# Selective scan, then a top-1 routed ternary expert feed-forward layer

A Trainium2 kernel in raw Bass, and a series of changes to it. Each change is traced through the code, then its result is given.

The kernel runs 64 scan turns (2 batches, 2 channel halves, 16 states): the scalar engine computes decays, the vector engine scans, GpSimd multiplies by C, and the tensor engine sums the products in PSUM. At 20 of the turns, `pool_turns`, GpSimd also forms the scan input from a B row that the sync queue loads into one of two buffers, at first in `yT` and from turn 52 in the halves of `mask_sb`. The 32 expert masks are loaded from sync trip 12 on, and from turn 20 to turn 51 they are transposed and copied into `wT`, whose last experts first hold the zeros that clear the DRAM tensor `xs`. Tokens are then scattered into `xs` by expert, reloaded in tiles, multiplied by expert weights picked at run time, and scattered to the output. Each engine has its own instruction stream, and explicit semaphores order all of them; one semaphore per ring slot counts the DMA loads.

## The inputs

The reference program's inputs, by name, type and shape:

~~~text
L0_attn_x: float32 [2, 1024, 256]
L0_attn_W_xproj: float32 [96, 256]
L0_attn_W_dt: float32 [256, 64]
L0_attn_b_dt: float32 [256]
L0_attn_A_log: float32 [256, 16]
L0_attn_D: float32 [256]
L0_ffn_weight: float32 [256, 256]
L0_ffn_scale: float32 [256]
L0_ffn_expert_masks: float32 [32, 256, 256]
L0_ffn_router_w: float32 [32, 256]
~~~

## The kernel

This version passes the check below. Parts that the changes do not touch are left out, as marked.

~~~python
import concourse.bass as bass
from concourse import mybir
from contextlib import ExitStack
P = 128
B, L, D = 2, 1024, 256
R, N = 64, 16
E = 32
T = B * L
TB = T // P
LB = L // P
DH = D // P
HC = 512
LH = L // HC
M = 64
TILES = 64
SLOTS = TILES * M
BLOCKS = SLOTS // P
QUADS = TILES // 4
LOADS = QUADS // 2
ROW = 2 * D + 2
RING = 4
POOL_STATES = (2, 5, 8, 11, 14)
GROUPS = B * DH
TURNS = GROUPS * N
MASK_FROM = N + 4
SPAN = 2 * D + 2 - D
SKIP = 2 * T
EPS = 1e-5
C_ID, C_TRI, C_ONE, C_RE, C_TILE, C_GO, C_TOK, C_END = 0, 128, 256, 384, 416, 480, 992, 1008
def selective_scan_then_routed_ternary_ffn(nc, x, w_xproj, w_dt, b_dt, a_log, d_skip,
# ... lines 31 to 33 left out
    ALU, ACT, AX = mybir.AluOpType, mybir.ActivationFunctionType, mybir.AxisListType
    xs = nc.dram_tensor("sorted_tokens", (SLOTS, ROW), fp32, kind="Internal").ap()
    bc_rows = nc.dram_tensor("bc_rows", (B, 2 * N, L), fp32, kind="Internal").ap()
    ctx = ExitStack()
    with ctx:
        def sb(name, shape, dt=fp32):
            return ctx.enter_context(nc.sbuf_tensor(name, shape, dt))
        def sem(name):
            return ctx.enter_context(nc.semaphore(name))
# ... lines 43 to 51 left out
        xnT = sb("xnT", [P, DH, T])
        rows = sb("rows", [P, TB, ROW])
        delta_and_u = rows[:, :, :].rearrange("p t c -> p (t c)")
        delta = delta_and_u[:, 0:DH * T].rearrange("p (h l) -> p h l", h=DH)
# ... lines 56 to 83 left out
        dA = sb("dA", [P, RING, L])
        xs_sb = sb("xs_sb", [P, 4, 4, ROW])
        h_and_prod = xs_sb[:, :, :, :].rearrange("p s t c -> p (s t c)")
        h = h_and_prod[:, 0:RING * L].rearrange("p (a l) -> p a l", a=RING)
# ... lines 88 to 91 left out
        mask_upper = mask_sb[:, :, :, :].bitcast(bf16).rearrange("p j h (i w) -> p j h i w", w=2)[:, :, :, :, 1]
        wT = sb("wT", [P, E, DH, D], fp16)
        flat = "p a l -> p (a l)"
        before = prod[:, :, :].rearrange(flat)
        wx_nat = before[0:96, 1024:1024 + D]
        wd_nat = before[:, 1536:1536 + DH * R].rearrange("p (h r) -> p h r", h=DH)
        early = wT[:, :, :, :].rearrange("p e h o -> p (e h o)").bitcast(fp32)
        zb = early[:, 0:4 * HC].rearrange("p (q c) -> p q c", q=4)
        soft = early[:, 4 * HC:8 * HC].rearrange("p (q c) -> p q c", q=4)
        bc_rest = early[:, 8 * HC:10 * HC].rearrange("p (c n) -> p c n", c=LH)
        bc_mid = early[:, 10 * HC:11 * HC].bitcast(bf16).rearrange("p (c n) -> p c n", c=LH)
        bc_low = early[:, 11 * HC:12 * HC].bitcast(bf16).rearrange("p (c n) -> p c n", c=LH)
        w_neg, w_pos = (early[:, n * HC:(n + 1) * HC].rearrange("p (h i) -> p h i", h=DH) for n in range(12, 14))
        after = dA[:, :, :].rearrange(flat)
        diff, ex, cand, where = (after[:, n * TB * E:(n + 1) * TB * E].rearrange("p (t e) -> p t e", t=TB)
                                 for n in range(4))
        upto = cand.rearrange("p t e -> p (t e)")
        past = after[0:TILES, 4 * TB * E:4 * TB * E + E]
        xsT = xn[:, :, :].rearrange("p t d -> p (t d)")[:, 0:2 * 2 * 4 * 3 * M // 2].bitcast(fp16).rearrange(
            "p (j b q t) -> p j b q t", j=2, b=2, q=4)
        xsT_tiles = xsT.rearrange("p j b q (s t) -> p j (b q) s t", t=M)
        y_sb = cb[:, 0:2, :].rearrange("p j (q t d) -> p (j q) t d", t=2, d=D)
        high_low = rows[:, :, 0:D].bitcast(fp16)
        x1 = rows[:, :, SPAN:SPAN + D]
        top_w, token = rows[:, :, SPAN - 2], rows[:, :, SPAN - 1]
        mx = sb("mx", [P, TB])
        se = sb("se", [P, TB])
        spare = route[:, 1, L // 2:L]
        first = sb("first", [P, TB])
        oh = spare[:, 0:TB * E // 2].bitcast(bf16).rearrange("p (t e) -> p t e", t=TB)
        cnt, cnt_t, ntile, incl, base = (spare[:, TB * E // 2 + n * E:TB * E // 2 + (n + 1) * E] for n in range(5))
        cnt, cnt_t = cnt.bitcast(i32), cnt_t.bitcast(i32)
        pos_f = sb("pos_f", [P, TB])
        pos = sb("pos", [P, TB], i32)
        te_f = route[0:TILES, 0, L // 2:L // 2 + 1]
        te = sb("te", [1, TILES], i32)
        no_token = sb("no_token", [P, 8])
        to_token = sb("to_token", [P, 8], i32)
        zero = wT[:, E - 4:E, :, :].rearrange("p e h o -> p (e h o)").bitcast(fp32)[:, 0:ROW]
        bank = ctx.enter_context(nc.psum_tensor("bank", [P, 8, HC], fp32))
        yacc = bank[:, 0:2, :].rearrange("p c n -> p (c n)")
        b_ps = [bank[:, 4 - 2 * n:6 - 2 * n, :].rearrange("p c n -> p (c n)") for n in range(2)]
        w_ps = bank[:, 7, :]
        r_ps = bank[:, 6, :]
        rw_ps, rw_mid_ps = r_ps[:, 0:DH * E], r_ps[:, DH * E:2 * DH * E]
        mask_ps = w_ps[:, 0:DH * D // 2].bitcast(bf16)
        s_x = [sem(f"x_loaded{q}") for q in range(4)]
        s_cst = sem("constants_loaded")
        s_early = sem("early_weights_loaded")
        s_alog = sem("a_log_loaded")
        s_late = sem("late_weights_loaded")
        s_mask = [sem(f"mask_loaded{j}") for j in range(4)]
        s_zero = sem("zeros_ready")
        s_zeroed = sem("sorted_zeroed")
        s_cast = sem("constants_cast")
        s_wq = sem("ternary_ready")
        s_wps = sem("weights_transposed")
        s_wsb = sem("weights_evacuated")
        s_w2 = sem("second_layer_weights_evacuated")
        s_amul = sem("a_exp_ready")
        s_a = sem("a_ready")
        s_ve = sem("variance_ready")
        s_lnv = sem("log_variance_ready")
        s_r0 = sem("rstd_guess")
        s_rstd = sem("rstd_ready")
        s_xn = sem("xn_ready")
        s_xnpool = sem("xn_ready_from_gpsimd")
        s_xnps = sem("xn_transposed")
        s_xnsb = sem("xnT_ready")
        s_xd = sem("projected")
        s_low = sem("xd_ready")
        s_bchi = sem("bc_high_ready")
        s_rest = sem("bc_rest_ready")
        s_bcmid = sem("bc_middle_ready")
        s_bclow = sem("bc_low_ready")
        s_bc3 = sem("bc3_ready")
        s_z = sem("z_ready")
# ... lines 169 to 187 left out
        s_sum = sem("product_summed")
        s_mps = sem("mask_transposed")
        s_wt = sem("mask_evacuated")
        s_wm = sem("expert_weights_ready")
# ... lines 192 to 226 left out
        EARLY, LATE = 3, 4
        lanes = slice(R, 96)
        PROMPT = 2
        POOLED = TB - 4
# ... lines 231 to 234 left out
        sign_ps = bank[:, 1, :]
        pool_turns = [k for k in range(TURNS) if k % N in POOL_STATES]
        of_pool = [sum(1 for p in pool_turns if p < k) for k in range(TURNS + 1)]
        of_dve = [k - of_pool[k] for k in range(TURNS + 1)]
        masks_done = MASK_FROM + E
        def b_buffer(k):
            half = of_pool[k] % 2
            if k < masks_done:
                return yT[:, 1, half, :]
            return mask_sb[:, 2 * half:2 * half + 2, :, :].rearrange("p j h i -> p (j h i)")
        ROUTER_AT, CENTRE_AT, SIGNS_AT = MASK_FROM, MASK_FROM + 2, MASK_FROM + 4
        LOGITS_AT = {2 * N + 8 + t: t for t in range(LB)}
        HALF_LOGITS_AT = {3 * N + 8 + t: t for t in range(LB)}
        SOFT_AT = {1: 2, 4: 3, 11: 4, 13: 5, 15: 6, 17: 7}
        DELTA_AT = {2: 2, 5: 3, 12: 4, 14: 5, 16: 6, 18: 7}
        PROJECT_AT = {7: 0, 9: 1}
        HIGH_AT = {8: 0, 10: 1}
        MIDDLE_AT = {11: 0, 13: 1}
        xn_bank = (2, 3, 6, 7)
        block = ctx.enter_context(nc.Block())
        @block.sync
        def _(sp):
            for q in range(4):
                sp.dma_start(x_sb[:, 4 * q:4 * q + 4, :], x_v[:, q // 2, 4 * (q % 2):4 * (q % 2) + 4, :]).then_inc(s_x[q], 16)
            sp.dma_start(w_nat[:, :, :], weight.rearrange("(h p) i -> p h i", p=P)).then_inc(s_late, 16)
            sp.dma_start(rw_nat[:, :], router_w).then_inc(s_late, 16)
            sp.dma_start(dsk[:, :], d_skip.rearrange("(h p) -> p h", p=P),
                         allow_slow_non_contiguous=True).then_inc(s_late, 16)
            sp.dma_start(scale_bc[:, :], scale.partition_broadcast(P)).then_inc(s_late, 16)
            def write_bc(b):
                sp.wait_ge(s_low, LH * (b + 1))
                sp.dma_start(bc_rows[b, :, :], xd[lanes, :]).then_inc(s_dump, 16)
            def load_c(k):
                b, n = k // (DH * N), k % N
                if k >= RING:
                    sp.wait_ge(s_prod, k - RING + 1)
                if k % (DH * N) == 0:
                    sp.wait_ge(s_dump, 16 * (b + 1))
                sp.dma_start(cb[:, k % RING, :], bc_rows[b, N + n, :].partition_broadcast(P)).then_inc(s_c[k % RING], 16)
            def load_b(i):
                k = pool_turns[i]
                b, n = k // (DH * N), k % N
                if i >= 2:
                    sp.wait_ge(s_scan, pool_turns[i - 2] + 1)
                if k >= masks_done:
                    sp.wait_ge(s_mps, E - 2 + 2 * (i % 2))
                sp.dma_start(b_buffer(k), bc_rows[b, n, :].partition_broadcast(P)).then_inc(s_bload[i % 2], 16)
            def load_mask(e):
                if e >= 4:
                    sp.wait_ge(s_mps, e - 3)
                sp.dma_start(mask_sb[:, e % 4, :, :], masks[e:e + 1, :, :].rearrange("e (h p) i -> p (e h) i", p=P)
                             ).then_inc(s_mask[e % 4], 16)
            def write_zeros(blk):
                sp.dma_start(xs[blk * P:(blk + 1) * P, :], zero).then_inc(s_zeroed, 16)
            write_bc(0)
            load_c(0)
            load_c(1)
            if pool_turns:
                sp.wait_ge(s_xnps, 2 * DH * LH)
                load_b(0)
            load_c(2)
            load_c(3)
            if pool_turns:
                load_b(1)
            sp.wait_ge(s_zero, 1)
            for k in range(TURNS):
                for i in range(2, len(pool_turns)):
                    if k == max(pool_turns[i - 2], masks_done - 2 + 2 * (i % 2) if pool_turns[i] >= masks_done else 0):
                        load_b(i)
                if k + RING < TURNS:
                    load_c(k + RING)
                if k < N:
                    write_zeros(2 * k)
                    write_zeros(2 * k + 1)
                if k == N - 4:
                    write_bc(1)
                e = k - MASK_FROM + 8
                if 0 <= e < 4:
                    load_mask(e)
                e = k - MASK_FROM + 3
                if 4 <= e < E:
                    load_mask(e)
            xs_v = xs.rearrange("(g t p) c -> g p t c", t=4, p=P)
            sp.wait_ge(s_scat, 16 * TB)
            for g in range(LOADS):
                if g >= 4:
                    sp.wait_ge(s_tps, 2 * g - 6)
                    sp.wait_ge(s_fin, 4 * g - 12)
                if g == 0:
                    sp.dma_start(xs_sb[:, 0, 0:2, :], xs_v[0, :, 0:2, :]).then_inc(s_xs0, 16)
                    sp.dma_start(xs_sb[:, 0, 2:4, :], xs_v[0, :, 2:4, :]).then_inc(s_xs[0], 16)
                else:
                    sp.dma_start(xs_sb[:, g % 4, :, :], xs_v[g]).then_inc(s_xs[g % 4], 16)
        @block.gpsimd
        def _(pool):
            pool.memset(zero, 0.0).then_inc(s_zero, 1)
            pool.wait_ge(s_late, 16 * LATE)
            pool.wait_ge(s_cst, 16)
            pool.tensor_scalar(w_neg[:, :, :], w_nat[:, :, :], -0.25, None, ALU.is_lt).then_inc(s_sign, 1)
            pool.tensor_scalar(w_pos[:, :, :], w_nat[:, :, :], 0.25, None, ALU.is_gt).then_inc(s_sign, 1)
            pool.wait_ge(s_sign, 2)
            pool.tensor_tensor(w_nat[:, :, :], w_pos[:, :, :], w_neg[:, :, :], ALU.subtract).then_inc(s_wq, 1)
            for dh in range(DH):
                pool.tensor_scalar(diag_d[:, dh, :], ident, dsk[:, dh:dh + 1], None, ALU.mult).then_inc(s_diag, 1)
            pool.wait_ge(s_rstd, 2)
            for t in range(POOLED, TB):
                pool.tensor_scalar(xn[:, t, :], x_sb[:, t, :], mv[:, t, 0:1], rstd[:, t:t + 1],
                                   ALU.subtract, ALU.mult).then_inc(s_xnpool, 1)
            def bx(k):
                i, b, dh = of_pool[k], k // (DH * N), k // N % DH
                pool.wait_ge(s_bload[i % 2], 16 * (i // 2 + 1))
                pool.wait_ge(s_u, 2 if k < N else 4 if k < 2 * N else 8)
                pool.tensor_tensor(b_buffer(k), b_buffer(k), u[:, dh, b * L:(b + 1) * L], ALU.mult).then_inc(s_gbx, 1)
            def product(k):
                j = k % RING
                pool.wait_ge(s_c[j], 16 * (k // RING + 1))
                pool.wait_ge(s_scan, k + 1)
                if k >= RING:
                    pool.wait_ge(s_sum, k - 3)
                pool.tensor_tensor(prod[:, j, :], h[:, j, :], cb[:, j, :], ALU.mult).then_inc(s_prod, 1)
            def bc_subtract_high(c):
                pool.wait_ge(s_bchi, c + 1)
                pool.tensor_tensor(bc_rest[lanes, c, :], xd[lanes, c * HC:(c + 1) * HC], bc3[lanes, L + c * HC:L + (c + 1) * HC],
                                   ALU.subtract).then_inc(s_rest, 1)
                pool.wait_ge(s_rest, c + 1)
            def bc_subtract_middle(c):
                pool.wait_ge(s_bcmid, c + 1)
                pool.tensor_tensor(bc_low[lanes, c, :], bc_rest[lanes, c, :], bc_mid[lanes, c, :], ALU.subtract).then_inc(s_bclow, 1)
                pool.wait_ge(s_bclow, c + 1)
            for k in range(TURNS):
                if k + 2 in pool_turns:
                    bx(k + 2)
                product(k)
                if k in HIGH_AT or k in MIDDLE_AT:
# ... lines 369 to 378 left out
            pool.memset(xsT_tiles[:, :, :, 1, :].rearrange("p j a t -> p (j a) t"), 0.0).then_inc(s_pad, 1)
            pool.wait_ge(s_zeroed, 16 * BLOCKS)
            for t in range(TB):
                if t == 0 or t == PROMPT:
                    pool.wait_ge(s_pos, 1 if t == 0 else 2)
                if t % LB == 0:
                    pool.wait_ge(s_topw, t // LB + 1)
                if t >= LB and t % 4 == 0:
                    pool.wait_ge(s_lov, t // 4 - Q4 // 2 + 1)
                pool.indirect_dma_start(xs, bass.IndirectOffsetOnAxis(ap=pos[:, t:t + 1], axis=0),
                                        rows[:, t, :], None).then_inc(s_scat, 16)
            for q in range(QUADS):
                f = q % 4
                for blk in range(2):
                    pool.wait_ge(s_fin, q * 2 + (blk + 1))
                    pool.indirect_dma_start(out_v, bass.IndirectOffsetOnAxis(ap=to_token[:, 2 * f + blk:2 * f + blk + 1], axis=0),
                                            y_sb[:, f, blk, :], None, bounds_check=T - 1, oob_is_err=False).then_inc(s_out[f], 16)
            for f in range(4):
                pool.wait_ge(s_out[f], 32 * (QUADS // 4))
        @block.scalar
        def _(act):
# ... lines 400 to 406 left out
            def rstd_guess(n, blocks):
                act.wait_ge(s_ve, n)
                act.activation(lnv[:, blocks], ve[:, blocks], ACT.Ln).then_inc(s_lnv, 1)
                act.wait_ge(s_lnv, n)
                act.activation(r0[:, blocks], lnv[:, blocks], ACT.Exp, scale=-0.5).then_inc(s_r0, 1)
            def xnT_out(b, q, src):
                act.wait_ge(s_xnps, DH * LH * b + q + 1)
                dh, c = q % DH, q // DH
                act.activation(xnT[:, dh, b * L + c * HC:b * L + (c + 1) * HC], src, ACT.Copy).then_inc(s_xnsb, 1)
            def low_out(b, c, src):
                act.wait_ge(s_xd, LH * b + c + 1)
                if b:
                    act.wait_ge(s_z, DH * LH)
                    act.wait_ge(s_bc3, LH)
                    act.wait_ge(s_dump, 16)
                act.activation(xd[:, c * HC:(c + 1) * HC], src[0:96, :], ACT.Copy).then_inc(s_low, 1)
            def soft_part(m, src):
                dh = m // 2 % DH
                bias = bdt[:, dh:dh + 1]
                act.wait_ge(s_z, m + 1)
                if m >= 4:
                    act.wait_ge(s_delta, m - 3)
                act.activation(zb[:, m % 4, :], src, ACT.Identity, bias=bias)
                act.activation(soft[:, m % 4, :], src, ACT.Abs, bias=bias).then_inc(s_abs, 1)
                act.wait_ge(s_abs, m + 1)
                act.activation(soft[:, m % 4, :], soft[:, m % 4, :], ACT.Exp, scale=-1.0).then_inc(s_exp, 1)
                act.wait_ge(s_exp, m + 1)
                act.activation(soft[:, m % 4, :], soft[:, m % 4, :], ACT.Ln, bias=1.0).then_inc(s_soft, 1)
            def bc_move(c, part):
                src = (bc_mid, bc_low)[part]
                act.activation(bc3[32 * part:32 * part + 32, L + c * HC:L + (c + 1) * HC], src[lanes, c, :],
                               ACT.Copy).then_inc(s_bc3, 1)
            rstd_guess(1, slice(0, LB))
            wd_ps, wx_ps = bank[0:R, 6, 0:D], bank[:, 6, D:D + DH * 96]
            act.wait_ge(s_wps, 1)
            act.activation(wxT[:, :, :], wx_ps.rearrange("p (h k) -> p h k", h=DH), ACT.Copy).then_inc(s_wsb, 1)
            act.activation(wdT[:, :], wd_ps, ACT.Copy).then_inc(s_wsb, 1)
            for q in range(DH * LH):
                xnT_out(0, q, bank[:, q, :])
            act.wait_ge(s_alog, 16)
            act.activation(a_exp[:, :, :], alog[:, :, :], ACT.Exp).then_inc(s_amul, 1)
            low_out(0, 0, bank[:, 4, :])
            rstd_guess(2, slice(LB, TB))
            low_out(0, 1, bank[:, 5, :])
            for m in range(2):
                soft_part(m, bank[:, m, :])
            for q in range(DH * LH):
                xnT_out(1, q, bank[:, xn_bank[q], :])
            def mask_out(e):
                act.wait_ge(s_mps, e + 1)
                if e == E - 4:
                    act.wait_ge(s_zeroed, 16 * BLOCKS)
                act.activation(wT[:, e, :, :].rearrange("p h o -> p (h o)"), mask_ps, ACT.Copy).then_inc(s_wt, 1)
            def decay(k):
                b, dh, n = k // (DH * N), k // N % DH, k % N
                if k in pool_turns:
                    to = b_ps[k % 2]
                    if k >= 2:
                        act.wait_ge(s_scan, k - 1)
                else:
                    to = dA[:, k % RING, :]
                    if k >= RING:
                        act.wait_ge(s_scan, k - 3)
                act.activation(to, delta[:, dh, b * L:(b + 1) * L], ACT.Exp, scale=a_neg[:, dh, n:n + 1]).then_inc(s_da, 1)
            def y_out(g, c=None):
                act.wait_ge(s_sum, N * (g + 1) if c is None else TURNS + c)
                cols = slice(0, L) if c is None else slice(c * HC, (c + 1) * HC)
                act.activation(yT[:, g // DH, g % DH, cols], yacc[:, cols], ACT.Copy).then_inc(s_yT, 1)
            act.wait_ge(s_a, 1)
            act.wait_ge(s_delta, 2)
            decay(0)
            for k in range(TURNS):
                if k + 1 == N:
                    act.wait_ge(s_delta, 4)
                if k + 1 == 2 * N:
                    act.wait_ge(s_delta, B * DH * LH)
                if k + 1 < TURNS:
                    decay(k + 1)
                if 0 <= k - MASK_FROM < E:
                    mask_out(k - MASK_FROM)
                if k >= N and k % N == 2:
                    y_out(k // N - 1)
                if k in SOFT_AT:
                    soft_part(SOFT_AT[k], w_ps)
                if k in PROJECT_AT:
                    low_out(1, PROJECT_AT[k], w_ps)
                if k in (N + 2, N + 3):
                    if k == N + 2:
                        act.wait_ge(s_bcmid, LH)
                        act.wait_ge(s_bclow, LH)
# ... lines 497 to 512 left out
            def x1_out(r):
                act.wait_ge(s_yps, r + 1)
                act.activation(x1[:, 2 * r:2 * r + 2, :], bank[:, x1_bank[r], :].rearrange("p (t d) -> p t d", d=D),
                               ACT.Copy).then_inc(s_x1, 1)
            def apply(t):
                act.activation(xn[:, t, :], x1[:, t, :], ACT.Identity, scale=rstd[:, t:t + 1],
                               bias=shift[:, t:t + 1]).then_inc(s_xn2, 1)
            def high_part(q):
                act.activation(high_low[:, 4 * q:4 * q + 4, 0:D], xn[:, 4 * q:4 * q + 4, :], ACT.Copy).then_inc(s_hi, 1)
            def exp_of(half):
                t = slice(half * LB, (half + 1) * LB)
                act.wait_ge(s_diffs, half + 1)
                act.activation(ex[:, t, :], diff[:, t, :], ACT.Exp).then_inc(s_ex, 1)
            act.wait_ge(s_bx, of_dve[TURNS])
            if pool_turns:
                act.wait_ge(s_gbx, len(pool_turns))
            for r in range(4):
                x1_out(r)
# ... lines 531 to 556 left out
            def quad_out(q, j, head=False):
                act.wait_ge(s_tps, q + 1)
                if not head:
                    act.wait_ge(s_mm, q - 1)
                act.activation(xsT_tiles[:, j, :, 0::2, :], bank[:, j, :].bitcast(fp16).rearrange("p (a s t) -> p a s t", s=2, t=M),
                               ACT.Copy).then_inc(s_tsb, 1)
# ... lines 563 to 569 left out
        def _(dve):
            step = [0]
            def then_next(ins):
                step[0] += 1
                ins.then_inc(s_dve, 1)
                dve.wait_ge(s_dve, step[0])
            def norm_stats(blocks, src=x_sb, between=None):
                for t in range(blocks.start, blocks.stop):
                    if x_wait and t % 4 == 0:
                        dve.wait_ge(s_x[t // 4], 16)
                    last = dve.bn_stats(st[:, t, :], src[:, t, :])
# ... lines 581 to 589 left out
            def norm_apply(n, blocks, done, src=x_sb, apply=None):
                dve.wait_ge(s_r0, n)
                then_next(dve.tensor_tensor(rr[:, blocks], r0[:, blocks], r0[:, blocks], ALU.mult))
                then_next(dve.tensor_tensor(rt[:, blocks], rr[:, blocks], ve[:, blocks], ALU.mult))
                then_next(dve.tensor_scalar(rr[:, blocks], rt[:, blocks], -0.5, 1.5, ALU.mult, ALU.add))
                dve.tensor_tensor(rstd[:, blocks], rr[:, blocks], r0[:, blocks], ALU.mult).then_inc(s_rstd, 1)
                dve.wait_ge(s_rstd, n)
                for t in range(blocks.start, blocks.stop if apply is None else apply):
                    dve.tensor_scalar(xn[:, t, :], src[:, t, :], mv[:, t, 0:1], rstd[:, t:t + 1],
                                      ALU.subtract, ALU.mult).then_inc(done, 1)
            def bc_parts():
# ... lines 601 to 606 left out
                for n, one in enumerate(steps):
                    for c in range(LH):
                        if n:
                            dve.wait_ge(s_dve, step[0] - 1)
                        else:
                            dve.wait_ge(s_low, c + 1)
                        one(c).then_inc(s_dve, 1)
# ... lines 614 to 617 left out
            def bc_high(c):
                dve.wait_ge(s_low, LH + c + 1)
                dve.tensor_copy(bc3[lanes, L + c * HC:L + (c + 1) * HC], xd[lanes, c * HC:(c + 1) * HC]).then_inc(s_bchi, 1)
            def bc_middle(c):
                dve.wait_ge(s_rest, c + 1)
                dve.tensor_copy(bc_mid[lanes, c, :], bc_rest[lanes, c, :]).then_inc(s_bcmid, 1)
            def delta_u(m):
                b, dh, c = m // 4, m // 2 % DH, m % 2
                cols = slice(b * L + c * HC, b * L + (c + 1) * HC)
                dve.wait_ge(s_soft, m + 1)
                dve.scalar_tensor_tensor(delta[:, dh, cols], zb[:, m % 4, :], 0.0, soft[:, m % 4, :], ALU.max, ALU.add).then_inc(s_delta, 1)
                dve.wait_ge(s_delta, m + 1)
                dve.tensor_tensor(u[:, dh, cols], delta[:, dh, cols], xnT[:, dh, cols], ALU.mult).then_inc(s_u, 1)
# ... lines 631 to 644 left out
            def scan(k):
                b, dh, j = k // (DH * N), k // N % DH, k % RING
                if k in pool_turns:
                    decays, bx = b_ps[k % 2], b_buffer(k)
                    dve.wait_ge(s_gbx, of_pool[k] + 1)
                else:
                    decays, bx = dA[:, j, :], b_ps[k % 2]
                    dve.wait_ge(s_bready, of_dve[k] + 1)
# ... lines 653 to 659 left out
            for k in range(TURNS):
                if k % N == 0 and k:
                    dve.wait_ge(s_u, 4 if k == N else 8)
                scan(k)
                if k in DELTA_AT:
# ... lines 665 to 683 left out
            def rstd_and_shift(half):
                blocks = slice(half * LB, half * LB + LB)
                dve.wait_ge(s_r0, half + 3)
                then_next(dve.tensor_tensor(rr[:, blocks], r0[:, blocks], r0[:, blocks], ALU.mult))
                then_next(dve.tensor_tensor(rt[:, blocks], rr[:, blocks], ve[:, blocks], ALU.mult))
                then_next(dve.tensor_scalar(rr[:, blocks], rt[:, blocks], -0.5, 1.5, ALU.mult, ALU.add))
                dve.tensor_tensor(rstd[:, blocks], rr[:, blocks], r0[:, blocks], ALU.mult).then_inc(s_rstd, 1)
                dve.wait_ge(s_rstd, half + 3)
                dve.scalar_tensor_tensor(shift[:, blocks], mv[:, blocks, 0], -1.0, rstd[:, blocks],
                                         ALU.mult, ALU.mult).then_inc(s_shift, 1)
            from_end = cst[:, C_RE:C_RE + E].unsqueeze(1).to_broadcast([P, LB, E])
            def largest(half):
                t = slice(half * LB, (half + 1) * LB)
                logits = bank[:, logit_bank[half], 0:LB * E].rearrange("p (t e) -> p t e", e=E)
                dve.wait_ge(s_logit, half + 1)
                then_next(dve.tensor_reduce(mx[:, t], logits, AX.X, ALU.max))
                dve.tensor_tensor(diff[:, t, :], logits, mx[:, t].unsqueeze(2).to_broadcast([P, LB, E]), ALU.subtract).then_inc(s_diff, 1)
            def one_hot(half):
                t = slice(half * LB, (half + 1) * LB)
                dve.wait_ge(s_diff, half + 1)
                then_next(dve.scalar_tensor_tensor(cand[:, t, :], diff[:, t, :], 0.0, from_end, ALU.is_equal, ALU.mult))
                then_next(dve.tensor_reduce(first[:, t], cand[:, t, :], AX.X, ALU.max))
                dve.tensor_tensor(oh[:, t, :], from_end, first[:, t].unsqueeze(2).to_broadcast([P, LB, E]), ALU.is_equal).then_inc(s_oh, 1)
            def scaled(half):
                t = slice(half * LB, (half + 1) * LB)
                dve.tensor_tensor(diff[:, t, :], diff[:, t, :], rstd[:, t].unsqueeze(2).to_broadcast([P, LB, E]),
                                  ALU.mult).then_inc(s_diffs, 1)
            def weights(half):
                t = slice(half * LB, (half + 1) * LB)
                dve.wait_ge(s_ex, half + 1)
                then_next(dve.tensor_reduce(se[:, t], ex[:, t, :], AX.X, ALU.add))
                dve.reciprocal(top_w[:, t], se[:, t])
                dve.tensor_copy(token[:, t], cst[:, C_TOK + half * LB:C_TOK + (half + 1) * LB]).then_inc(s_topw, 1)
# ... lines 717 to 760 left out
            for e in range(0, E, 8):
                eight = wT[:, e:e + 8, :, :].rearrange("p e h o -> p e (h o)")
                signs = sign_ps if e < E // 2 else wqT[:, :, :].rearrange("p h o -> p (h o)")
                dve.tensor_tensor(eight, eight, signs.unsqueeze(1).to_broadcast([P, 8, DH * D]), ALU.mult).then_inc(s_wm, 1)
            def finish(q, s, times, sent=None):
                f, rows_of = s % 4, xs_sb[:, s // 2, 2 * (s % 2):2 * (s % 2) + 2, :]
                here = slice(2 * f, 2 * f + 2)
                dve.wait_ge(s_xs0 if s == 0 and sent is None else s_xs[s // 2], times)
                if sent is not None:
                    dve.wait_ge(s_out[f], sent)
                dve.tensor_scalar(no_token[:, here], rows_of[:, :, SPAN - 1], 0.0, float(SKIP), ALU.is_equal, ALU.mult).then_inc(s_none, 1)
                dve.wait_ge(s_mm, q + 1)
                dve.tensor_tensor(y_sb[:, f, :, :], bank[:, 2 + f, :].rearrange("p (t d) -> p t d", t=2),
                                  scale_bc[:, :].unsqueeze(1).to_broadcast([P, 2, D]), ALU.mult).then_inc(s_ysb, 1)
                dve.wait_ge(s_none, q + 1)
                dve.scalar_tensor_tensor(to_token[:, here], no_token[:, here], -1.0, rows_of[:, :, SPAN - 1],
                                         ALU.add, ALU.add).then_inc(s_to, 1)
                dve.wait_ge(s_ysb, q + 1)
                dve.wait_ge(s_to, q + 1)
                for blk in range(2):
                    dve.scalar_tensor_tensor(y_sb[:, f, blk, :], y_sb[:, f, blk, :], rows_of[:, blk, SPAN - 2:SPAN - 1],
                                             rows_of[:, blk, SPAN:SPAN + D], ALU.mult, ALU.add).then_inc(s_fin, 1)
            for s in range(8):
                finish(s, s, 16, sent=32 if s >= 4 else None)
            with dve.Fori(1, QUADS // 8) as i:
                for s in range(8):
                    finish(i * 8 + s, s, i * 16 + 16, sent=i * 64 + 32 * (s // 4))
        @block.tensor
        def _(pe):
# ... lines 790 to 797 left out
            def turn_xn(b, q, dst):
                dh, c = q % DH, q // DH
                for t in range(4):
                    blk = b * LB + 4 * c + t
                    if blk < POOLED:
                        pe.wait_ge(s_xn, blk + 1)
                    else:
                        pe.wait_ge(s_xnpool, blk - POOLED + 1)
                    mm = pe.transpose(dst[:, t * P:(t + 1) * P], xn[:, blk, dh * P:(dh + 1) * P], ident)
                mm.then_inc(s_xnps, 1)
            def project(b, c, dst):
                cols = slice(b * L + c * HC, b * L + (c + 1) * HC)
                pe.wait_ge(s_xnsb, DH * LH * b + DH * (c + 1))
                for dh in range(DH):
                    mm = pe.matmul(dst[0:96, :], wxT[:, dh, :], xnT[:, dh, cols], start=(dh == 0), stop=(dh == DH - 1))
                mm.then_inc(s_xd, 1)
            def delta_in(m, dst):
                b, dh, c = m // 4, m // 2 % DH, m % 2
                pe.wait_ge(s_low, LH * b + c + 1)
                pe.matmul(dst, wdT[:, dh * P:(dh + 1) * P], xd[0:R, c * HC:(c + 1) * HC], start=True, stop=True).then_inc(s_z, 1)
# ... lines 818 to 825 left out
            def prepare(k):
                if k in SOFT_AT:
                    m = SOFT_AT[k]
                    pe.wait_ge(s_abs, m)
                    pe.wait_ge(s_low, LH if m < 4 else B * LH)
                    delta_in(m, w_ps)
                if k in PROJECT_AT:
                    c = PROJECT_AT[k]
                    pe.wait_ge(s_abs, 4)
                    pe.wait_ge(s_low, LH + c)
                    project(1, c, w_ps)
# ... lines 837 to 839 left out
            def b_rows(k):
                b, n = k // (DH * N), k % N
                if k >= 2:
                    pe.wait_ge(s_scan, k - 1)
                for c in range(LH):
                    cols = slice(b * L + c * HC, b * L + (c + 1) * HC)
                    mm = pe.matmul(b_ps[k % 2][:, c * HC:(c + 1) * HC], pick[:, n:n + 1].to_broadcast([96, P]),
                                   bc3[:, cols], start=True, stop=True)
                mm.then_inc(s_bready, 1)
            def turn_signs(dst):
                for ic in range(DH):
                    for oc in range(DH):
                        mm = pe.transpose(dst[:, ic * D + oc * P:ic * D + (oc + 1) * P],
                                          w_nat[:, oc, ic * P:(ic + 1) * P], ident)
                mm.then_inc(s_wps, 1)
            def turn_mask(e, j, times):
                pe.wait_ge(s_mask[j], times)
                pe.wait_ge(s_wt, e)
                for ic in range(DH):
                    for oc in range(DH):
                        mm = pe.transpose(mask_ps[:, ic * D + oc * P:ic * D + (oc + 1) * P],
                                          mask_upper[:, j, oc, ic * P:(ic + 1) * P], ident_bf[:, :])
                mm.then_inc(s_mps, 1)
            def skip_and_residual(g, t):
                b, dh = g // DH, g % DH
                cols = yacc[:, t * P:(t + 1) * P]
                pe.matmul(cols, diag_d[:, dh, :], xnT[:, dh, b * L + t * P:b * L + (t + 1) * P],
                          start=False, stop=False, skip_group_check=True)
                pe.matmul(cols, x_sb[:, b * LB + t, dh * P:(dh + 1) * P], ident,
                          start=False, stop=False, skip_group_check=True)
            def sums(k, j, first=False, last=False, apart=False):
                pe.wait_ge(s_prod, k + 1)
                for c in range(LH):
                    mm = pe.matmul(yacc[:, c * HC:(c + 1) * HC], ident, prod[:, j, c * HC:(c + 1) * HC],
                                   start=first, stop=last, skip_group_check=True)
                    if apart and c == 0:
                        mm.then_inc(s_sum, 1)
                mm.then_inc(s_sum, 1)
# ... lines 878 to 886 left out
            def logits(half, t, dh, first):
                return pe.matmul(bank[:, logit_bank[half], t * E:(t + 1) * E], yT[:, half, dh, t * P:(t + 1) * P],
                                 rw_mid[:, dh, :], start=first, stop=(dh == DH - 1), skip_group_check=True)
            for k in range(TURNS):
                g, n = k // N, k % N
                if k == 2 * N:
                    pe.wait_ge(s_bc3, LH + 4)
                if k and k not in pool_turns:
                    b_rows(k)
                if 0 <= k - MASK_FROM < E:
                    turn_mask(k - MASK_FROM, k % 4, 16 * ((k - MASK_FROM) // 4 + 1))
                if k >= N and n == 2:
                    pe.wait_ge(s_yT, g)
                if k >= 2:
# ... lines 901 to 932 left out
            def turn_x1(r):
                for t in range(2):
                    for dh in range(DH):
                        blk = 2 * r + t
                        mm = pe.transpose(bank[:, x1_bank[r], t * D + dh * P:t * D + (dh + 1) * P],
                                          yT[:, blk // LB, dh, (blk % LB) * P:(blk % LB + 1) * P], ident)
                mm.then_inc(s_yps, 1)
            sums(TURNS - 2, (TURNS - 2) % RING)
# ... lines 941 to 956 left out
            def keep_clock(n, dst):
                for _ in range(n):
                    pe.matmul(dst, ident16[:, :], wT[:, 0, :, :].rearrange("p h o -> p (h o)"), start=True, stop=True)
            pe.wait_ge(s_oh, 2)
            pe.wait_ge(s_cast, 3)
# ... lines 962 to 969 left out
            def turn(q, s, times, head=False):
                j = s % 2
                pe.wait_ge(s_xs0 if s == 0 and head else s_xs[s // 2], times)
                if not head:
                    pe.wait_ge(s_tsb, q - 1)
                tps = bank[:, j, :].bitcast(fp16)
                parts = xs_sb[:, s // 2, 2 * (s % 2):2 * (s % 2) + 2, 0:D].bitcast(fp16)
                for blk in range(2):
                    for part in range(4):
                        at = (4 * blk + part) * P
                        mm = pe.transpose(tps[:, at:at + P], parts[:, blk, part * P:(part + 1) * P], ident16[:, :])
                mm.then_inc(s_tps, 1)
            def experts_of(q):
                _, experts = nc.values_load_multi_w_load_instructions(
                    te[0:1, bass.ds(q * 4, 4)], engines=[mybir.EngineType.PE], min_val=0, max_val=E - 1,
                    skip_runtime_bounds_check_because="VectorE takes the minimum with E - 1, and a count is not negative")
                return experts
            def multiply(q, f, experts, head=False):
                pe.wait_ge(s_tsb, q + 1)
                if not head:
                    pe.wait_ge(s_ysb, q - 3)
                for tile in range(4):
                    blk, odd = tile // 2, tile % 2
                    for part in range(4):
                        mm = pe.matmul(bank[:, 2 + f, blk * D:(blk + 1) * D],
                                       xsT[:, f % 2, blk, part, odd * M:odd * M + P],
                                       wT[:, bass.ds(experts[tile], 1), part % 2, :].rearrange("p e o -> p (e o)"),
                                       start=(odd == 0 and part == 0), stop=(odd == 1 and part == 3))
                mm.then_inc(s_mm, 1)
            experts = [experts_of(q) for q in range(2)]
# ... lines 1000 to 1010 left out
_INS = ['L0_attn_x', 'L0_attn_W_xproj', 'L0_attn_W_dt', 'L0_attn_b_dt', 'L0_attn_A_log', 'L0_attn_D',
        'L0_ffn_weight', 'L0_ffn_scale', 'L0_ffn_expert_masks', 'L0_ffn_router_w']
def _constants():
    import numpy as np
    c = np.zeros((P, C_END), np.float32)
    c[:, C_ID:C_ID + P] = np.eye(P)
    c[:, C_TRI:C_TRI + P] = np.triu(np.ones((P, P)), 1) - 1
    c[:, C_ONE:C_ONE + P] = 1.0
    c[:, C_RE:C_RE + E] = E - np.arange(E)
    c[:, C_TILE:C_TILE + TILES] = np.arange(TILES)
    c[:, C_GO:C_GO + E * TB] = np.arange(E * TB) % TB > 0
    c[:, C_TOK:C_TOK + TB] = 1 + np.arange(P)[:, None] + P * np.arange(TB)
    return c
def kernel(**inputs):
# ... lines 1025 to 1030 left out
    for name in _INS + ["constants"]:
        a = _constants() if name == "constants" else _np.ascontiguousarray(inputs[name])
        arrays[f"in_{name}_dram"] = a
        args.append(nc.dram_tensor(f"in_{name}_dram", a.shape, _mybir.dt.from_np(a.dtype), kind="ExternalInput").ap())
    args.append(nc.dram_tensor("out_0_dram", (B, L, D), _mybir.dt.float32, kind="ExternalOutput").ap())
# ... lines 1036 to 1039 left out
~~~

## The check

Each version is built for the chip and then run in the instruction-level simulator with its race detector on. The run must end, and the outputs must be finite and agree with the reference within bounds. A version can fail by a data race (a PSUM bank conflict among them), a semaphore race, a deadlock, NaN or inf, wrong values, a read of memory that it has not written, or a refusal by the build. The simulator fills memory that was never written with NaN and refuses most reads of bytes that still belong to an earlier tile.

## Change 1, to the kernel above

This one passes the check and is taken as given; some later changes start from it.

~~~diff
--- before.py
+++ after.py
@@ -327,7 +327,7 @@
                     sp.dma_start(xs_sb[:, g % 4, :, :], xs_v[g]).then_inc(s_xs[g % 4], 16)
         @block.gpsimd
         def _(pool):
-            pool.memset(zero, 0.0).then_inc(s_zero, 1)
+            pool.memset(zero[:, :], 0.0).then_inc(s_zero, 1)
             pool.wait_ge(s_late, 16 * LATE)
             pool.wait_ge(s_cst, 16)
             pool.tensor_scalar(w_neg[:, :, :], w_nat[:, :, :], -0.25, None, ALU.is_lt).then_inc(s_sign, 1)
~~~

## Change 2, on top of change 1

~~~diff
--- before.py
+++ after.py
@@ -127,7 +127,7 @@
         te = sb("te", [1, TILES], i32)
         no_token = sb("no_token", [P, 8])
         to_token = sb("to_token", [P, 8], i32)
-        zero = wT[:, E - 4:E, :, :].rearrange("p e h o -> p (e h o)").bitcast(fp32)[:, 0:ROW]
+        zero = sb("zero", [P, SPAN])
         bank = ctx.enter_context(nc.psum_tensor("bank", [P, 8, HC], fp32))
         yacc = bank[:, 0:2, :].rearrange("p c n -> p (c n)")
         b_ps = [bank[:, 4 - 2 * n:6 - 2 * n, :].rearrange("p c n -> p (c n)") for n in range(2)]
@@ -277,7 +277,7 @@
                 if i >= 2:
                     sp.wait_ge(s_scan, pool_turns[i - 2] + 1)
                 if k >= masks_done:
-                    sp.wait_ge(s_mps, E - 2 + 2 * (i % 2))
+                    sp.wait_ge(s_mps, E)
                 sp.dma_start(b_buffer(k), bc_rows[b, n, :].partition_broadcast(P)).then_inc(s_bload[i % 2], 16)
             def load_mask(e):
                 if e >= 4:
@@ -285,7 +285,7 @@
                 sp.dma_start(mask_sb[:, e % 4, :, :], masks[e:e + 1, :, :].rearrange("e (h p) i -> p (e h) i", p=P)
                              ).then_inc(s_mask[e % 4], 16)
             def write_zeros(blk):
-                sp.dma_start(xs[blk * P:(blk + 1) * P, :], zero).then_inc(s_zeroed, 16)
+                sp.dma_start(xs[blk * P:(blk + 1) * P, 0:SPAN], zero[:, :]).then_inc(s_zeroed, 16)
             write_bc(0)
             load_c(0)
             load_c(1)
@@ -298,9 +298,6 @@
                 load_b(1)
             sp.wait_ge(s_zero, 1)
             for k in range(TURNS):
-                for i in range(2, len(pool_turns)):
-                    if k == max(pool_turns[i - 2], masks_done - 2 + 2 * (i % 2) if pool_turns[i] >= masks_done else 0):
-                        load_b(i)
                 if k + RING < TURNS:
                     load_c(k + RING)
                 if k < N:
@@ -308,6 +305,9 @@
                     write_zeros(2 * k + 1)
                 if k == N - 4:
                     write_bc(1)
+                for i in range(2, len(pool_turns)):
+                    if k == max(pool_turns[i - 2], masks_done - 1 if pool_turns[i] >= masks_done else 0):
+                        load_b(i)
                 e = k - MASK_FROM + 8
                 if 0 <= e < 4:
                     load_mask(e)
@@ -454,8 +454,6 @@
                 xnT_out(1, q, bank[:, xn_bank[q], :])
             def mask_out(e):
                 act.wait_ge(s_mps, e + 1)
-                if e == E - 4:
-                    act.wait_ge(s_zeroed, 16 * BLOCKS)
                 act.activation(wT[:, e, :, :].rearrange("p h o -> p (h o)"), mask_ps, ACT.Copy).then_inc(s_wt, 1)
             def decay(k):
                 b, dh, n = k // (DH * N), k // N % DH, k % N
~~~

The change gives `zero` its own `SPAN`-wide buffer, zeroes only those columns of `xs`, drops the `s_zeroed` wait in `mask_out`, and retimes `load_b`. Two things are to be checked: whether `load_b` is issued without needing, through `load_c` and `s_prod`, a `product` queued behind the `bx` awaiting it, and whether columns of `xs` beyond `SPAN` are written before use.

Load 16 serves turn 53. Its trip is `max(pool_turns[14], masks_done - 1)` = max(46, 51) = 51, and in that trip `load_c(55)` stands ahead of it. `load_c(55)` waits for `s_prod` at 55 - 4 + 1 = 52, which is `product(51)`. In GpSimd's trip 51, 53 is in `pool_turns`, so `bx(53)` is queued ahead of `product(51)`. `bx(53)` awaits `s_bload[0]` at 16 * (16 // 2 + 1) = 144, while the eight even loads 0 to 14 give 128.

The circle is closed: `load_b(16)` sits behind `load_c(55)`, that behind `product(51)`, that behind `bx(53)`, and that behind `load_b(16)`. Scan 53, which needs `s_gbx` at 17, stops too.

`write_zeros` now covers columns 0 to 257 of 514. The scatter fills 16 * 128 = 2048 of 4096 rows, yet `xs_v[g]` reads whole rows, so columns 258 to 513 of the others are read unwritten. That is a second fault, of the check's rule only: those rows get `to_token` 4095, beyond `T - 1`. The loads follow the scatter, so the deadlock comes first.

Verdict: it deadlocks.

Result: the version deadlocked.

~~~text
DeadlockException: Deadlock detected!
simulate(): machine quiescent with 51 timeline(s) still parked — deadlock:
  core 0 I-1189: parked on SemWait { wait: SyncWait { sync_type: semaphore, id: 158, ant_name: Some("scan_done"), wait_mode: sem_ge_imm, wait_value: Some(55), wait_reg: None }, receive_overhead_ns: 8 }
  core 0 I-1191: parked on DeviceAcquire { device: Engine { engine: Activation, component: WAIT_STAGE }, role: OTHER, parts: DeviceParts { mask: 65535, mode: 0 } }
  core 0 I-1193: parked on DeviceAcquire { device: Engine { engine: Activation, component: WAIT_STAGE }, role: OTHER, parts: DeviceParts { mask: 65535, mode: 0 } }
  core 0 I-1195: parked on DeviceAcquire { device: Engine { engine: Activation, component: WAIT_STAGE }, role: OTHER, parts: DeviceParts { mask: 65535, mode: 0 } }
[cut]
~~~

## Change 3, on top of change 1

~~~diff
--- before.py
+++ after.py
@@ -127,7 +127,7 @@
         te = sb("te", [1, TILES], i32)
         no_token = sb("no_token", [P, 8])
         to_token = sb("to_token", [P, 8], i32)
-        zero = wT[:, E - 4:E, :, :].rearrange("p e h o -> p (e h o)").bitcast(fp32)[:, 0:ROW]
+        zero = sb("zero", [P, SPAN])
         bank = ctx.enter_context(nc.psum_tensor("bank", [P, 8, HC], fp32))
         yacc = bank[:, 0:2, :].rearrange("p c n -> p (c n)")
         b_ps = [bank[:, 4 - 2 * n:6 - 2 * n, :].rearrange("p c n -> p (c n)") for n in range(2)]
@@ -285,7 +285,7 @@
                 sp.dma_start(mask_sb[:, e % 4, :, :], masks[e:e + 1, :, :].rearrange("e (h p) i -> p (e h) i", p=P)
                              ).then_inc(s_mask[e % 4], 16)
             def write_zeros(blk):
-                sp.dma_start(xs[blk * P:(blk + 1) * P, :], zero).then_inc(s_zeroed, 16)
+                sp.dma_start(xs[blk * P:(blk + 1) * P, 0:SPAN], zero[:, :]).then_inc(s_zeroed, 16)
             write_bc(0)
             load_c(0)
             load_c(1)
@@ -298,9 +298,6 @@
                 load_b(1)
             sp.wait_ge(s_zero, 1)
             for k in range(TURNS):
-                for i in range(2, len(pool_turns)):
-                    if k == max(pool_turns[i - 2], masks_done - 2 + 2 * (i % 2) if pool_turns[i] >= masks_done else 0):
-                        load_b(i)
                 if k + RING < TURNS:
                     load_c(k + RING)
                 if k < N:
@@ -308,6 +305,8 @@
                     write_zeros(2 * k + 1)
                 if k == N - 4:
                     write_bc(1)
+                if k in pool_turns and of_pool[k] + 2 < len(pool_turns):
+                    load_b(of_pool[k] + 2)
                 e = k - MASK_FROM + 8
                 if 0 <= e < 4:
                     load_mask(e)
@@ -454,8 +453,6 @@
                 xnT_out(1, q, bank[:, xn_bank[q], :])
             def mask_out(e):
                 act.wait_ge(s_mps, e + 1)
-                if e == E - 4:
-                    act.wait_ge(s_zeroed, 16 * BLOCKS)
                 act.activation(wT[:, e, :, :].rearrange("p h o -> p (h o)"), mask_ps, ACT.Copy).then_inc(s_wt, 1)
             def decay(k):
                 b, dh, n = k // (DH * N), k // N % DH, k % N
~~~

The change gives `zero` its own `SPAN`-wide buffer, zeroes only those columns of `xs`, drops `mask_out`'s `s_zeroed` wait, and issues `load_b` at pool turns after `load_c`. Two things are to be checked: whether every `load_mask` needed for the `s_mps` value `load_b` awaits is issued before that wait, and whether columns of `xs` beyond `SPAN` are written before use.

At trip 46, `of_pool[46]` is 14, so the sync queue calls `load_b(16)` for turn 53. Since 53 is not below `masks_done` = 52, the call runs `sp.wait_ge(s_mps, E - 2 + 2 * (i % 2))`, a wait for 30. The 30th increment is that of `turn_mask(29)`, which the tensor engine reaches at turn 49 and which awaits `s_mask[1]` at 16 * (29 // 4 + 1) = 128. Loads 1, 5, up to 25 are seven and give 112. The eighth, `load_mask(29)`, has `e = k - MASK_FROM + 3` = 29 at this same trip 46, and its call stands below `load_b`.

So the sync queue waits for a transpose whose mask it would itself load next. `mask_out(29)` also stays waiting for 30, and the engines stop: a deadlock.

`zero[:, :]` clears columns 0 to 257 only. The scatter covers 2048 of the 4096 rows, and `xs_v[g]` reads all 514 columns, so the rest holds columns nobody wrote. This second fault breaks only the check's rule, since `to_token` for those rows is 4095, above `T - 1`. It lies after the loop, behind the deadlock.

Verdict: it deadlocks.

Result: the version deadlocked.

~~~text
DeadlockException: Deadlock detected!
simulate(): machine quiescent with 18 timeline(s) still parked — deadlock:
  core 0 I-1171: parked on SemWait { wait: SyncWait { sync_type: semaphore, id: 161, ant_name: Some("mask_transposed"), wait_mode: sem_ge_imm, wait_value: Some(30), wait_reg: None }, receive_overhead_ns: 8 }
  core 0 I-1173: parked on DeviceAcquire { device: Engine { engine: Activation, component: WAIT_STAGE }, role: OTHER, parts: DeviceParts { mask: 65535, mode: 0 } }
  core 0 I-1175: parked on DeviceAcquire { device: Engine { engine: Activation, component: WAIT_STAGE }, role: OTHER, parts: DeviceParts { mask: 65535, mode: 0 } }
  core 0 I-1177: parked on DeviceAcquire { device: Engine { engine: Activation, component: WAIT_STAGE }, role: OTHER, parts: DeviceParts { mask: 65535, mode: 0 } }
[cut]
~~~

## Change 4, to the kernel above

~~~diff
--- before.py
+++ after.py
@@ -277,7 +277,7 @@
                 if i >= 2:
                     sp.wait_ge(s_scan, pool_turns[i - 2] + 1)
                 if k >= masks_done:
-                    sp.wait_ge(s_mps, E - 2 + 2 * (i % 2))
+                    sp.wait_ge(s_mps, E)
                 sp.dma_start(b_buffer(k), bc_rows[b, n, :].partition_broadcast(P)).then_inc(s_bload[i % 2], 16)
             def load_mask(e):
                 if e >= 4:
~~~

The change makes `load_b`, for turns from `masks_done` on, wait for `s_mps` to reach `E` whichever half of `mask_sb` it fills. Two things are to be checked: whether the last `turn_mask` can run without any `load_c` or `load_mask` queued behind this wait, and whether the `bx` that awaits this load on `s_bload` holds back no `product` needed to reach that `turn_mask`.

Of the loads for turns from 52 on, `load_b(16)` and `load_b(18)` have even `i`, and only their wait rises, from 30 to 32. `load_b(16)` is called at sync trip `max(46, 50)` = 50, ahead of `load_c(54)`. The 32nd `s_mps` increment is `turn_mask(31)`, at tensor turn 51. Its mask is loaded where `k - MASK_FROM + 3` is 31, trip 48, and `load_c(53)` went out at trip 49. All masks and the C rows through turn 53 are therefore already issued, and nothing queued behind the wait is needed.

`bx(53)` awaits `load_b(16)` and stands in GpSimd's trip 51, ahead of `product(51)`. Products 0 to 50 precede it and are free. Tensor turn 51 first runs `b_rows(51)`, which needs `s_scan` at 50, then `turn_mask(31)`, which needs `s_wt` at 31 from `mask_out(30)`. The sums trail by two turns, as the closing `sums(TURNS - 2, ...)` after the loop shows, so no earlier turn needs product 51. Scan 53 is the first scan to need `bx(53)`. The wait is met, and 32 also covers either half's last mask read.

Verdict: it passes the check.

Result: the version passed the check.

## Change 5, on top of change 1

~~~diff
--- before.py
+++ after.py
@@ -454,8 +454,6 @@
                 xnT_out(1, q, bank[:, xn_bank[q], :])
             def mask_out(e):
                 act.wait_ge(s_mps, e + 1)
-                if e == E - 4:
-                    act.wait_ge(s_zeroed, 16 * BLOCKS)
                 act.activation(wT[:, e, :, :].rearrange("p h o -> p (h o)"), mask_ps, ACT.Copy).then_inc(s_wt, 1)
             def decay(k):
                 b, dh, n = k // (DH * N), k // N % DH, k % N
~~~

The change removes from `mask_out` the wait for `s_zeroed` that preceded the write of expert `E - 4` into `wT`. Two things are to be checked: whether every `write_zeros` transfer has finished reading `zero` before `mask_out` overwrites the bytes of `wT` it occupies, and whether the `s_zeroed` wait on the gpsimd queue orders all zero writes to `xs` before the scatter.

`zero` occupies experts 28 and 29 of `wT` and the first two fp32 words of expert 30, so `mask_out(28)` is the first overwrite. The 32 `write_zeros` transfers are issued on the sync queue in trips 0 to 15. `load_mask(28)` is issued there in trip 45. `mask_out(28)` awaits `s_mps` at 29, and `turn_mask(28)` awaits `s_mask[0]` at 128, which is all eight loads of that slot, number 28 included. Both kinds of transfer span 128 partitions and so use all 16 engines. The Trainium skill, page "DMA: Bandwidth & Descriptors", states that when a later descriptor of one queue completes on an engine, an earlier one has finished reading. The completed mask load thus proves on every engine that `zero` has been read.

Finished reading is not finished writing, and for `xs` this kernel has its own order. Each `write_zeros` adds 16 to `s_zeroed`, 32 * 16 = 512 in total. `pool.wait_ge(s_zeroed, 16 * BLOCKS)` awaits exactly 512 ahead of the first scatter, so every zero has landed before a token row is sent to `xs`.

Verdict: it passes the check.

Result: the version passed the check.
